# A change to a kernel

A Trainium2 kernel in raw Bass. Each change is traced through the code before it is run; then its result is given, and at the end why.

## The kernel

This version passes the check below. Parts that the changes do not touch are left out, as marked.

~~~python
import numpy as np
import concourse.bass as bass
from concourse import mybir
from concourse.alu_op_type import AluOpType as ALU
from contextlib import ExitStack
P = 128
BLOCKS_PER_GROUP = 4
TABLES = 2
Y_RING = 8
SUM_LAG = 3
NEG_SLOPE = 0.2
LN_EPS = 1e-5
DENOM_EPS = 1e-10
LOWEST = -3.0e38
def build_program(nc, xT, x, src_cols, dst_cols, src_row, dst_row, eT, w_cols,
                  W0, b0, W1, b1, W2, b2, Wg, Wcat, WcatT, a_src, a_dst, out):
    f32, f32r, bf16, i32 = mybir.dt.float32, mybir.dt.float32r, mybir.dt.bfloat16, mybir.dt.int32
    ACT, AX = mybir.ActivationFunctionType, mybir.AxisListType
    D, N = xT.shape
    E = src_row.shape[0]
    H0, H1, OUT = W0.shape[1], W1.shape[1], W2.shape[1]
    HEADS, HD = a_src.shape[0], a_src.shape[1]
    DK = D // P
    NT = -(-N // P)
    NB = -(-E // P)
    NG = -(-NB // BLOCKS_PER_GROUP)
    GE = BLOCKS_PER_GROUP * P
    NPAIR = -(-NB // 2)
# ... lines 29 to 31 left out
    KS = S1[2] + R1
# ... lines 33 to 35 left out
    AW = OUT + 2
    BW = OUT + HEADS
    TR = (NT + 1) * P
    TC = 5
    NC = -(-NT // TC)
    TQ = NT * HEADS
    RQ = 125
    QC = E // RQ
    WB = P
    assert D % P == 0 and N + P <= TR and E % RQ == 0 and TQ <= P and HEADS == 4
    assert 0 < R1 <= 32 and NG <= P and Y_RING % TABLES == 0
    def rows_of_tile(t):
        return min(P, N - t * P)
    def rows_of_block(b):
        return min(P, E - b * P)
    def blocks_of_group(g):
        return range(g * BLOCKS_PER_GROUP, min((g + 1) * BLOCKS_PER_GROUP, NB))
    def blocks_of_pair(q):
        return range(2 * q, min(2 * q + 2, NB))
    def pairs_of_group(g):
        return range(2 * g, min(2 * g + 2, NPAIR))
    def pairs(g):
        return list(pairs_of_group(g)) if 0 <= g < NG else []
    def edges_of_group(g):
        return min(GE, E - g * GE)
    def k1(c):
        return P if c < F1 else R1
    def k2(m):
        return min(K2, H1 - m * K2)
    def same_rows(blocks):
        full = [b for b in blocks if rows_of_block(b) == P]
        return [r for r in (full, [b for b in blocks if rows_of_block(b) < P]) if r]
    ctx = ExitStack()
    with ctx:
        def sb(name, shape, dt=f32, scope=ctx):
            return scope.enter_context(nc.sbuf_tensor(name, shape, dt))
        def sem(name):
            return ctx.enter_context(nc.semaphore(name))
        TA = nc.dram_tensor("TA", [N, H0], f32).ap()
        TB = nc.dram_tensor("TB", [N, H0], f32).ap()
        HT = nc.dram_tensor("HT", [N, OUT], f32).ap()
        RD = nc.dram_tensor("RD", [2, E], bf16).ap()
        accA = [nc.dram_tensor(f"accA{k}", [TR, AW], f32).ap() for k in range(TABLES)]
        accB = nc.dram_tensor("accB", [TR, BW], f32).ap()
# ... lines 80 to 83 left out
        p_f = sb("p_f", [P, 1])
# ... lines 85 to 95 left out
        low_all = sb("low_all", [P, NG])
        dup = sb("dup", [P, NB])
        to_a = sb("to_a", [P, NB], i32)
        to_b = sb("to_b", [P, NG], i32)
# ... lines 100 to 102 left out
        mv = sb("mv", [P, NT, 2])
        std = sb("std", [P, NT])
        rstd = sb("rstd", [P, NT])
        eps = sb("eps", [P, 1])
        zeros = sb("zeros", [P, BW])
# ... lines 108 to 118 left out
        GAR, GBR = 3, 2
# ... lines 120 to 139 left out
        GA = sb("GA", [P, GAR * BLOCKS_PER_GROUP, H0], f32, sa)
        GB = sb("GB", [P, GBR * BLOCKS_PER_GROUP, H0], f32, sa)
# ... lines 142 to 155 left out
        EQR = 3 * BLOCKS_PER_GROUP
# ... lines 157 to 163 left out
        node = sb("node", [P, 2, TQ], f32, sc)
# ... lines 165 to 173 left out
        TSR = 2
        tab = sb("tab", [P, TSR, TABLES, TC, BW], f32, s1)
        XTR = 4
# ... lines 177 to 182 left out
        HGR = 27
        Hg = sb("Hg", [P, HGR * BLOCKS_PER_GROUP, OUT], f32, sc)
        REMG = 2
        rem = sb("rem", [P, 2, 2, REMG * GE], bf16, s2)
        HOTR = 4
# ... lines 188 to 191 left out
        XBR = 3
# ... lines 193 to 198 left out
        bank = [ctx.enter_context(nc.psum_tensor(f"bank{i}", [P, 512], f32)) for i in range(8)]
        PT, PL1, PG, P2, PY = bank[0:2], bank[2:4], bank[4], bank[5], bank[6:8]
        s_const = sem("s_const")
        s_dc = sem("s_dc")
# ... lines 203 to 206 left out
        s_zero = sem("s_zero")
# ... lines 208 to 252 left out
        s_lowp = sem("s_lowp")
        s_lows = sem("s_lows")
# ... lines 255 to 259 left out
        s_mv = sem("s_mv")
        s_std = sem("s_std")
        s_rstd = sem("s_rstd")
# ... lines 263 to 267 left out
        s_H = sem("s_H")
        s_hc = sem("s_hc")
        s_sl = sem("s_sl")
# ... lines 271 to 298 left out
        PARTS = 4
        tiles_per_part = -(-NT // PARTS)
        part_of_tile = [t // tiles_per_part for t in range(NT)]
        def part_cols(i):
            return slice(i * tiles_per_part * P, min((i + 1) * tiles_per_part * P, N))
        def ring_total(ring, slot, n):
            return 16 * len([i for i in range(n) if i % ring == slot])
        def group_arrivals(ring, g):
            return 16 * sum(len(blocks_of_group(i)) for i in range(g % ring, g + 1, ring))
        def wait_stage_n0(eng):
            for k in range(N0R):
                eng.wait_ge(s_ta[k], ring_total(N0R, k, NT))
                eng.wait_ge(s_tb[k], ring_total(N0R, k, NT))
            eng.wait_ge(s_rd, 16)
            eng.wait_ge(s_wl, 4)
        def wait_stage_a(eng):
            for k in range(TABLES):
                eng.wait_ge(s_scA[k], ring_total(TABLES, k, NB))
        def tiles_of_chunk(c):
            return range(c * TC, min((c + 1) * TC, NT))
        def load_tables(eng, tables, width, base):
            for c in range(NC):
                u, tiles = base + c, tiles_of_chunk(c)
                if u >= TSR:
                    eng.wait_ge(s_res, NT * ((u - TSR) // NC) + tiles_of_chunk((u - TSR) % NC)[-1] + 1)
                for k, table in enumerate(tables):
                    eng.dma_start(tab[:, u % TSR, k, 0:len(tiles), 0:width],
                                  table[tiles[0] * P:(tiles[-1] + 1) * P, :].rearrange("(t p) d -> p t d", p=P))\
                       .then_inc(s_tab[u % TSR], 16)
        def chunk_arrivals(u):
            return 16 * sum(TABLES if v < NC else 1 for v in range(u % TSR, u + 1, TSR))
        def if_outside(eng):
            eng.wait_ge(s_b2, B2["outside"])
            return eng.If(eng.value_load(outside[0:1, 0:1], min_val=0, max_val=1))
        block = ctx.enter_context(nc.Block())
        DC, B2 = {}, {}
        @block.vector
        def _(dve):
            dc = [0]
            def const(ins, name=None):
                dc[0] += 1
                ins.then_inc(s_dc, 1)
                dve.wait_ge(s_dc, dc[0])
                DC[name] = dc[0]
            def lo(o, full, hi):
                return dve.tensor_tensor(o, full, hi.bitcast(f32), ALU.subtract)
# ... lines 345 to 394 left out
            def add_rows(g):
                dve.wait_ge(s_ga[g % GAR], group_arrivals(GAR, g))
                dve.wait_ge(s_gb[g % GBR], group_arrivals(GBR, g))
                for run in same_rows(blocks_of_group(g)):
                    n, k = rows_of_block(run[0]), len(run)
                    a, b = run[0] % (GAR * BLOCKS_PER_GROUP), run[0] % (GBR * BLOCKS_PER_GROUP)
                    last = dve.tensor_tensor(GA[0:n, a:a + k, :], GA[0:n, a:a + k, :], GB[0:n, b:b + k, :], ALU.add)
                last.then_inc(s_add, 1)
            def h1_lo(g, c):
                u, n = C1 * g + c, edges_of_group(g)
                dve.wait_ge(s_h1h, u + 1)
                if c < F1:
                    last = lo(h1l[:, g % 2, c, 0:n], h1f[:, c, 0:n], h1h[:, g % 2, c, 0:n])
                else:
                    last = lo(h1s[S1[1]:S1[1] + R1, g % 2, 0:n], h1f[0:R1, c, 0:n], h1s[0:R1, g % 2, 0:n])
                last.then_inc(s_h1l, 1)
            def h2_lo(g, m):
                u, n = C2 * g + m, edges_of_group(g)
                dve.wait_ge(s_h2h, u + 1)
                lo(h2l[0:k2(m), g % 2, m, 0:n], h2f[0:k2(m), m, 0:n], h2h[0:k2(m), g % 2, m, 0:n]).then_inc(s_h2l, 1)
            def edge_lo(g):
                n = edges_of_group(g)
                dve.wait_ge(s_eh, g + 1)
                lo(el[:, g % 2, 0:n], ef[:, g % 2, 0:n], eh[:, g % 2, 0:n]).then_inc(s_el, 1)
            def multiply(q):
                k, n = len(blocks_of_pair(q)), rows_of_block(2 * q)
                dve.wait_ge(s_L2, q + 1)
                dve.wait_ge(s_gate, q + 1)
                if q >= 2:
                    dve.wait_ge(s_ml, q - 1)
                dve.tensor_tensor(mf[0:n, q % 2, 0:k, :].rearrange("p i d -> p (i d)"), P2[0:n, 0:k * OUT],
                                  gate[0:n, q % 2, 0:k, :].rearrange("p i d -> p (i d)"), ALU.mult).then_inc(s_mul, 1)
            def gated_lo(q):
                k, n = len(blocks_of_pair(q)), rows_of_block(2 * q)
                dve.wait_ge(s_mh, q + 1)
                lo(ml[0:n, q % 2, 0:k, 0:OUT], mf[0:n, q % 2, 0:k, :], mh[0:n, q % 2, 0:k, 0:OUT]).then_inc(s_ml, 1)
# ... lines 431 to 460 left out
            for s in range(-2, NG + 1):
# ... lines 462 to 486 left out
                if 0 <= s + 1 < NG:
                    h1_lo(s + 1, 2)
                    h1_lo(s + 1, 3)
            def residual(c, u, width, divide):
                tiles = tiles_of_chunk(c)
                k = len(tiles)
                dve.wait_ge(s_tab[u % TSR], chunk_arrivals(u))
                divide(tab[:, u % TSR, :, 0:k, 0:width], tiles, k, u)
                for t in tiles:
                    n = rows_of_tile(t)
                    dve.wait_ge(s_res, NT * (u // NC) + t + 1)
                    dve.bn_stats(stats[0:n, t, :], xn[0:n, t, :]).then_inc(s_stat, 1)
                for t in tiles:
                    n = rows_of_tile(t)
                    dve.wait_ge(s_stat, NT * (u // NC) + t + 1)
                    dve.bn_aggr(mv[0:n, t, :], stats[0:n, t, :]).then_inc(s_mv, 1)
            def mean(rows, tiles, k, u):
                t0 = tiles[0]
                dve.tensor_tensor(rows[:, 0], rows[:, 0], rows[:, 1], ALU.add).then_inc(s_sum, 1)
                dve.wait_ge(s_sum, u + 1)
                dve.tensor_scalar(cden[:, t0:t0 + k, 0:1], rows[:, 0, :, OUT:OUT + 1], 1.0, None, ALU.max)\
                    .then_inc(s_cden, 1)
                dve.wait_ge(s_cden, u + 1)
                dve.reciprocal(cinv[:, t0:t0 + k, 0:1], cden[:, t0:t0 + k, 0:1]).then_inc(s_cinv, 1)
                dve.wait_ge(s_cinv, u + 1)
                for j, t in enumerate(tiles):
                    n = rows_of_tile(t)
                    dve.scalar_tensor_tensor(xn[0:n, t, :], rows[0:n, 0, j, 0:OUT], cinv[0:n, t, 0:1],
                                             xn[0:n, t, :], ALU.mult, ALU.add).then_inc(s_res, 1)
            def attention(rows, tiles, k, u):
                t0 = tiles[0]
                dve.tensor_scalar(cden[:, t0:t0 + k, :], rows[:, 0, :, OUT:BW], DENOM_EPS, None, ALU.add)\
                    .then_inc(s_cden, 1)
                dve.wait_ge(s_cden, u + 1)
                dve.reciprocal(cinv[:, t0:t0 + k, :], cden[:, t0:t0 + k, :]).then_inc(s_cinv, 1)
                dve.wait_ge(s_cinv, u + 1)
                heads = rows[:, 0, :, 0:OUT].rearrange("p t (h d) -> p t h d", d=HD)
                dve.tensor_tensor(heads, heads, cinv[:, t0:t0 + k, :].unsqueeze(3).to_broadcast([P, k, HEADS, HD]),
                                  ALU.mult).then_inc(s_att, 1)
                dve.wait_ge(s_att, u - NC + 1)
                for j, t in enumerate(tiles):
                    n = rows_of_tile(t)
                    dve.tensor_tensor(xn[0:n, t, :], xn[0:n, t, :], rows[0:n, 0, j, 0:OUT], ALU.add).then_inc(s_res, 1)
            def normalise(base):
                dve.wait_ge(s_std, base // NT + 1)
                dve.reciprocal(rstd[:, :], std[:, :]).then_inc(s_rstd, 1)
                dve.wait_ge(s_rstd, base // NT + 1)
                for t in range(NT):
                    n = rows_of_tile(t)
                    dve.tensor_scalar(xn[0:n, t, :], xn[0:n, t, :], mv[0:n, t, 0:1], rstd[0:n, t:t + 1],
                                      ALU.subtract, ALU.mult).then_inc(s_x1, 1)
            def node_scores(t):
                n = rows_of_tile(t)
                dve.wait_ge(s_H, t + 1)
                dve.tensor_copy(node[0:n, :, t * HEADS:(t + 1) * HEADS],
                                bank[t % 4][0:n, OUT:OUT + 2 * HEADS].rearrange("p (s h) -> p s h", h=HEADS))\
                    .then_inc(s_sl, 1)
            whole, rest = E // GE, E % GE
            if rest:
                const(dve.tensor_reduce(low_g[0:NG, 0:1], dst_g[0:NG, 0:rest], AX.X, ALU.min))
                const(dve.tensor_reduce(low_g[0:whole, 1:2], dst_g[0:whole, rest:GE], AX.X, ALU.min))
                const(dve.tensor_tensor(low_g[0:whole, 0:1], low_g[0:whole, 0:1], low_g[0:whole, 1:2], ALU.min))
            else:
                const(dve.tensor_reduce(low_g[:, 0:1], dst_g[:, :], AX.X, ALU.min))
            wait_stage_a(dve)
            dve.tensor_scalar(low_row[:, :], iota_row[0:NG, :], 0.0, low_g[:, 0:1], ALU.mult, ALU.add).then_inc(s_low, 1)
            const(dve.memset(ablk[:, :, :], 0.0), "ablk")
            const(dve.memset(node[:, :, :], 0.0))
            dve.wait_ge(s_xn, 48)
            for c in range(NC):
                residual(c, c, AW, mean)
            dve.wait_ge(s_lowp, 1)
            dve.tensor_copy(low_all[:, :], bank[1][:, 0:NG]).then_inc(s_lows, 1)
            dve.wait_ge(s_lows, 1)
            dve.tensor_scalar(to_b[:, :], low_all[:, :], p_f[:, :], None, ALU.add).then_inc(s_lows, 1)
            for g0, g1 in ((0, NB // BLOCKS_PER_GROUP), (NB // BLOCKS_PER_GROUP, NG)):
                b0_, k = g0 * BLOCKS_PER_GROUP, min(BLOCKS_PER_GROUP, NB - g0 * BLOCKS_PER_GROUP)
                if g1 > g0:
                    v = slice(b0_, b0_ + (g1 - g0) * k)
                    const(dve.tensor_tensor(dst_rel[:, v].rearrange("p (g k) -> p g k", k=k),
                                            dst_f[:, v].rearrange("p (g k) -> p g k", k=k),
                                            low_all[:, g0:g1].unsqueeze(2).to_broadcast([P, g1 - g0, k]),
                                            ALU.subtract))
            normalise(0)
            for t in range(NT):
                node_scores(t)
            dve.wait_ge(s_sl, NT)
            const(dve.tensor_copy(node_p[:, 0], node[:, :, :]))
            const(dve.tensor_tensor(node_rest[:, :, :], node[:, :, :], node_p[:, 0], ALU.subtract))
            const(dve.tensor_copy(node_p[:, 1], node_rest[:, :, :]))
            const(dve.tensor_tensor(node_p[:, 2], node_rest[:, :, :], node_p[:, 1], ALU.subtract), "node")
            def one_hot(g):
                i, n = g // REMG, edges_of_group(g)
                if g % REMG == 0:
                    dve.wait_ge(s_rem[i % 2], 16 * (i // 2 + 1))
                if g >= HOTR:
                    dve.wait_ge(s_O, g - HOTR + 1)
                a = (g % REMG) * GE
                for side in range(2):
                    dve.tensor_scalar(hot[:, g % HOTR, side, 0:n], rem[:, i % 2, side, a:a + n], p_f[:, :], None,
                                      ALU.is_equal).then_inc(s_hot, 1)
            def own_tile(g):
                if g >= 2:
                    dve.wait_ge(s_pick, 2 * (g - 1))
                for run in same_rows(blocks_of_group(g)):
                    n, b, k = rows_of_block(run[0]), run[0], len(run)
                    j = b % BLOCKS_PER_GROUP
                    last = dve.tensor_tensor(
                        own[0:n, g % 2, 2 * j:2 * (j + k), :], tile_row[0:n, :].unsqueeze(1).to_broadcast([n, 2 * k, NT]),
                        tile_c[0:n, b:b + k, :].rearrange("p b s -> p (b s)").unsqueeze(2).to_broadcast([n, 2 * k, NT]),
                        ALU.is_equal)
                last.then_inc(s_own, 1)
# ... lines 599 to 613 left out
            def edge_scores(g):
                dve.wait_ge(s_pick, 2 * g + 2)
                for run in same_rows(blocks_of_group(g)):
                    n, b, k = rows_of_block(run[0]), run[0], len(run)
                    j = b % BLOCKS_PER_GROUP
                    last = dve.tensor_reduce(score[0:n, b:b + k, :],
                                             picked[0:n, g % 2, j:j + k, :].rearrange("p b (u h) -> p b h u", h=HEADS),
                                             AX.X, ALU.add)
                last.then_inc(s_sc, 1)
# ... lines 623 to 631 left out
            b2 = [0]
            def step(ins, name=None):
                b2[0] += 1
                ins.then_inc(s_b2, 1)
                dve.wait_ge(s_b2, b2[0])
                B2[name] = b2[0]
# ... lines 638 to 654 left out
            step(dve.tensor_scalar(outside[:, :], top_all[0:1, 1:2], float(WB), None, ALU.is_ge), "outside")
            def weigh(o, rows, weights, n, k):
                return dve.tensor_tensor(o.rearrange("p k (h d) -> p k h d", d=HD),
                                         rows.rearrange("p k (h d) -> p k h d", d=HD),
                                         weights.unsqueeze(3).to_broadcast([n, k, HEADS, HD]), ALU.mult)
# ... lines 660 to 677 left out
            with if_outside(dve):
# ... lines 679 to 687 left out
                for b in range(NB):
# ... lines 689 to 704 left out
                    dve.wait_ge(s_utof, 2 * b + 2)
                    dve.tensor_scalar(to_u[0:n, :], to_f[0:n, 1:2], trash[0:n, :], None, ALU.add).then_inc(s_uto, 1)
                    dve.wait_ge(s_uto, b + 1)
                    dve.wait_ge(s_ug, 16 * (b + 1))
                    dve.tensor_copy(xb[0:n, 0, 0, OUT:BW], score[0:n, b, :])
                    weigh(xb[0:n, 0, 0:1, 0:OUT], Hg[0:n, 0:1, :], score[0:n, b:b + 1, :], n, 1).then_inc(s_ux, 1)
            for c in range(NC):
                residual(c, NC + c, BW, attention)
            normalise(NT)
        @block.sync
        def _(sp):
            sp.dma_start(W0f[:, :, :], W0.rearrange("(k p) n -> p k n", p=P)).then_inc(s_w0, 16)
            for i in range(PARTS):
                sp.dma_start(xTf[:, :, part_cols(i)],
                             xT[:, part_cols(i)].rearrange("(k p) n -> p k n", p=P)).then_inc(s_ldx[i], 16)
# ... lines 720 to 732 left out
                sp.dma_start(W2f[0:k2(m), m, :], W2[m * K2:m * K2 + k2(m), :]).then_inc(s_ldw, 16)
                sp.dma_start(b1c[0:k2(m), m:m + 1],
                             b1[m * K2:m * K2 + k2(m)].rearrange("(p a) -> p a", a=1)).then_inc(s_ldw, 16)
            sp.dma_start(W2f[k2(C2 - 1):k2(C2 - 1) + 1, C2 - 1, :],
                         b2.rearrange("(a n) -> a n", a=1)).then_inc(s_ldw, 16)
            sp.dma_start(Wgf[:, :], Wg).then_inc(s_ldw, 16)
            def clear(table, width):
                sp.dma_start(table.rearrange("(t p) d -> p t d", p=P),
                             zeros[:, 0:width].unsqueeze(1).to_broadcast([P, TR // P, width])).then_inc(s_zero, 16)
            sp.wait_ge(s_dc, DC["zeros"])
            for table in accA:
                clear(table, AW)
            for t in range(NT):
                n = rows_of_tile(t)
                sp.wait_ge(s_n0a, t + 1)
                sp.dma_start(TA[t * P:t * P + n, :], stA[0:n, t % N0R, :]).then_inc(s_ta[t % N0R], 16)
                sp.wait_ge(s_n0b, t + 1)
                sp.dma_start(TB[t * P:t * P + n, :], stB[0:n, t % N0R, :]).then_inc(s_tb[t % N0R], 16)
            sp.wait_ge(s_dc, DC["rem"])
            sp.dma_start(RD.rearrange("k (p j) -> p k j", p=RQ), rem_b[:, :, :]).then_inc(s_rd, 16)
            wait_stage_n0(sp)
            for g in range(NG):
                n = edges_of_group(g)
                if g >= 2:
                    sp.wait_ge(s_eh, g - 1)
                    sp.wait_ge(s_el, g - 1)
                sp.dma_start(ef[:, g % 2, 0:n], eT[:, g * GE:g * GE + n]).then_inc(s_e[g % 2], 16)
                if g >= 2:
                    sp.wait_ge(s_dup, g * BLOCKS_PER_GROUP - BLOCKS_PER_GROUP)
                sp.dma_start(bcast_i[:, g % 2, 0:n],
                             src_row[g * GE:g * GE + n].partition_broadcast(P)).then_inc(s_bc[g % 2], 16)
                if g == 8:
                    clear(accB, BW)
                if g == 4:
                    full = (N // P) * P
                    sp.dma_start(xn[:, 0:N // P, :], x[0:full, :].rearrange("(t p) d -> p t d", p=P)).then_inc(s_xn, 16)
                    sp.dma_start(xn[0:N - full, N // P, :], x[full:N, :]).then_inc(s_xn, 16)
                    sp.dma_start(w_c[:, :], w_cols).then_inc(s_xn, 16)
            wait_stage_a(sp)
            sp.dma_start(Wc[:, :, 0:OUT], Wcat.rearrange("(k p) n -> p k n", p=P)).then_inc(s_ldc, 16)
            sp.dma_start(WcT[:, :, :], WcatT.rearrange("(k p) n -> p k n", p=P)).then_inc(s_ldc, 16)
            sp.wait_ge(s_dc, DC["ablk"])
            for h in range(HEADS):
                k, r = divmod(h * HD, P)
                sp.dma_start(ablk[r:r + HD, k, h:h + 1], a_src[h, :, :]).then_inc(s_ldc, 16)
                sp.dma_start(ablk[r:r + HD, k, HEADS + h:HEADS + h + 1], a_dst[h, :, :]).then_inc(s_ldc, 16)
            load_tables(sp, accA, AW, 0)
            for t in range(NT):
                n = rows_of_tile(t)
                sp.wait_ge(s_hc, t + 1)
                sp.dma_start(HT[t * P:t * P + n, :], hst[0:n, t % 4, :]).then_inc(s_ht[t % 4], 16)
            for i in range(0, -(-NG // REMG)):
                a, n = i * REMG * GE, min(REMG * GE, E - i * REMG * GE)
# ... lines 786 to 792 left out
                    n = rows_of_block(b)
                    if b >= 1:
                        sp.wait_ge(s_udup, b)
                    sp.dma_start(bcast_i[:, 0, 0:n], dst_row[b * P:b * P + n].partition_broadcast(P)).then_inc(s_ubc, 16)
                sp.wait_ge(s_us, 16 * NB)
            sp.wait_ge(s_scB, 16 * NG)
            load_tables(sp, [accB], BW, NC)
            for t in range(NT):
                n = rows_of_tile(t)
                sp.wait_ge(s_x1, NT + t + 1)
                sp.dma_start(out[t * P:t * P + n, :], xn[0:n, t, :]).then_inc(s_out, 16)
            sp.wait_ge(s_out, 16 * NT)
        @block.gpsimd
        def _(pool):
            pool.iota(iota_i[:, :], pattern=[[1, P]], base=0, channel_multiplier=0).then_inc(s_const, 1)
            pool.iota(p_i[:, :], pattern=[[0, 1]], base=0, channel_multiplier=1).then_inc(s_const, 1)
            wait_stage_n0(pool)
            def add_to_table(table, rows, sums):
                return pool.indirect_dma_start(
                    out=table, out_offset=bass.IndirectOffsetOnAxis(ap=rows, axis=0), in_=sums, in_offset=None,
                    bounds_check=TR - 1, oob_is_err=True, compute_op=ALU.add)
            def gather_a(b, g):
                n = rows_of_block(b)
                pool.indirect_dma_start(
                    out=GA[0:n, b % (GAR * BLOCKS_PER_GROUP), :], out_offset=None, in_=TA,
                    in_offset=bass.IndirectOffsetOnAxis(ap=src_c[0:n, b:b + 1], axis=0)).then_inc(s_ga[g % GAR], 16)
            def gather_b(b, g):
                n = rows_of_block(b)
                pool.indirect_dma_start(
                    out=GB[0:n, b % (GBR * BLOCKS_PER_GROUP), :], out_offset=None, in_=TB,
                    in_offset=bass.IndirectOffsetOnAxis(ap=dst_c[0:n, b:b + 1], axis=0)).then_inc(s_gb[g % GBR], 16)
            def scatter_a(b):
                n = rows_of_block(b)
                pool.wait_ge(s_Yc, b + 1)
                if b >= TABLES:
                    pool.wait_ge(s_scA[b % TABLES], 16 * (b // TABLES))
                add_to_table(accA[b % TABLES], to_a[0:n, b:b + 1], ystage[0:n, b % Y_RING, 0:AW])\
                    .then_inc(s_scA[b % TABLES], 16)
            for s in range(-3, NG + SUM_LAG):
                ahead, behind = s + 3, s - SUM_LAG
                if behind == 0:
                    pool.wait_ge(s_zero, 16 * TABLES)
                for j in range(BLOCKS_PER_GROUP):
                    if 0 <= ahead < NG and j < len(blocks_of_group(ahead)):
                        if j == 0 and ahead >= GAR:
                            pool.wait_ge(s_T, C1 * (ahead - GAR + 1))
                        if j == 0 and ahead >= GBR:
                            pool.wait_ge(s_add, ahead - GBR + 1)
                        gather_a(blocks_of_group(ahead)[j], ahead)
                        gather_b(blocks_of_group(ahead)[j], ahead)
                    if 0 <= behind < NG and j < len(blocks_of_group(behind)):
                        if j == 0:
                            pool.wait_ge(s_to, behind + 1)
                        scatter_a(blocks_of_group(behind)[j])
            def gather_h_rows(b, slot, landed):
                n = rows_of_block(b)
                pool.indirect_dma_start(
                    out=Hg[0:n, slot, :], out_offset=None, in_=HT,
                    in_offset=bass.IndirectOffsetOnAxis(ap=src_c[0:n, b:b + 1], axis=0)).then_inc(landed, 16)
            def gather_h(g):
                if g >= HGR:
                    pool.wait_ge(s_xb, g - HGR + 1)
                for b in blocks_of_group(g):
                    gather_h_rows(b, b % (HGR * BLOCKS_PER_GROUP), s_hg[g % HGR])
            def scatter_b(g):
                pool.wait_ge(s_YBc, g + 1)
                if g >= 1:
                    pool.wait_ge(s_scB, 16 * g)
                add_to_table(accB, to_b[:, g:g + 1], ystage[:, g % Y_RING, :]).then_inc(s_scB, 16)
            for k in range(4):
                pool.wait_ge(s_ht[k], ring_total(4, k, NT))
            for g in range(min(HGR, NG)):
                gather_h(g)
            pool.wait_ge(s_b2, B2["top"])
            pool.partition_all_reduce(top_all[:, :], top[:, :], P, bass.bass_isa.ReduceOp.max).then_inc(s_top, 1)
            pool.wait_ge(s_lows, 2)
            pool.wait_ge(s_zero, 16 * (TABLES + 1))
            for g in range(NG + 2):
                if HGR <= g + HGR - 2 < NG:
                    gather_h(g + HGR - 2)
                if g >= 2:
                    scatter_b(g - 2)
            with if_outside(pool):
                pool.wait_ge(s_scB, 16 * NG)
                for b in range(NB):
                    n = rows_of_block(b)
                    if b >= 1:
                        pool.wait_ge(s_ux, b)
                    else:
                        pool.wait_ge(s_xb, NG)
                    gather_h_rows(b, 0, s_ug)
                    pool.wait_ge(s_uto, b + 1)
                    pool.wait_ge(s_uy, b + 1)
                    if b >= 1:
                        pool.wait_ge(s_us, 16 * b)
                    add_to_table(accB, to_u[0:n, :], ystage[0:n, 0, :]).then_inc(s_us, 16)
        @block.tensor
        def _(pe):
            def split_product(o, lh, ll, rh, rl, first, last):
                pe.matmul(o, lh, rh, start=first, stop=False)
                pe.matmul(o, lh, rl, start=False, stop=False)
                return pe.matmul(o, ll, rh, start=False, stop=last)
            pe.wait_ge(s_wl, 1)
            for t in range(NT):
                n = rows_of_tile(t)
                pe.wait_ge(s_xl, part_of_tile[t] + 1)
                for half in range(2):
                    u = 2 * t + half
                    if u >= 8:
                        pe.wait_ge(s_n0a if half == 0 else s_n0b, t - 3)
                    o = bank[u % 8][0:n, 0:H0]
                    for k in range(DK):
# ... lines 905 to 908 left out
            def transpose_chunk(g, c):
                u = C1 * g + c
                if c == 0:
                    pe.wait_ge(s_add, g + 1)
                if u >= 2:
                    pe.wait_ge(s_tanh1, u - 1)
                for j, b in enumerate(blocks_of_group(g)):
                    n = rows_of_block(b)
                    last = pe.transpose(PT[u % 2][0:k1(c), j * P:j * P + n],
                                        GA[0:n, b % (GAR * BLOCKS_PER_GROUP), c * P:c * P + k1(c)],
                                        ident[0:n, 0:n])
                last.then_inc(s_T, 1)
# ... lines 921 to 934 left out
            def gate_pair(g, q):
                pe.wait_ge(s_el, g + 1)
                if q >= 1:
                    pe.wait_ge(s_gate, q)
                for i, b in enumerate(blocks_of_pair(q)):
                    n, a = rows_of_block(b), (b - g * BLOCKS_PER_GROUP) * P
                    last = split_product(PG[0:n, i * OUT:(i + 1) * OUT], eh[:, g % 2, a:a + n],
                                         el[:, g % 2, a:a + n], Wgh[:, :], Wgl[:, :], True, True)
                last.then_inc(s_G, 1)
# ... lines 944 to 956 left out
            def block_sums(b):
                n, q = rows_of_block(b), b // 2
                pe.wait_ge(s_ml, q + 1)
                pe.wait_ge(s_eq, b + 1)
                if b >= 2:
                    pe.wait_ge(s_Yc, b - 1)
                o = PY[b % 2][0:n, 0:AW]
                pe.matmul(o, eqA[0:n, b % EQR, 0:n], mh[0:n, q % 2, b % 2, :], start=True, stop=False)
                pe.matmul(o, eqA[0:n, b % EQR, 0:n], ml[0:n, q % 2, b % 2, :], start=False, stop=True)\
                    .then_inc(s_Y, 1)
# ... lines 967 to 970 left out
            def pair_sums(g, i):
                for q in pairs(g)[i:i + 1]:
                    for b in blocks_of_pair(q):
                        block_sums(b)
# ... lines 975 to 1006 left out
            def x1_transposes(t):
                n = rows_of_tile(t)
                pe.wait_ge(s_x1, t + 1)
                if t >= 4:
                    pe.wait_ge(s_x1c, t - 3)
                for k in range(DK):
                    last = pe.transpose(bank[4 + t % 4][:, k * P:k * P + n], xn[0:n, t, k * P:(k + 1) * P],
                                        ident[0:n, 0:n])
                last.then_inc(s_x1t, 1)
            def node_products(t):
                n = rows_of_tile(t)
                pe.wait_ge(s_x1c, t + 1)
                if t >= 4:
                    pe.wait_ge(s_hc, t - 3)
                for k in range(DK):
                    last = pe.matmul(bank[t % 4][0:n, 0:OUT + 2 * HEADS], x1T[:, t % XTR, k, 0:n], Wc[:, k, :],
                                     start=k == 0, stop=k == DK - 1)
                last.then_inc(s_H, 1)
# ... lines 1025 to 1066 left out
        def rows_copy(act, copy, t):
            n = rows_of_tile(t)
            act.wait_ge(s_H, t + 1)
            act.wait_ge(s_sl, t + 1)
            if t >= 4:
                act.wait_ge(s_ht[t % 4], 16 * (t // 4))
            copy(hst[0:n, t % 4, :], bank[t % 4][0:n, 0:OUT]).then_inc(s_hc, 1)
        @block.scalar
        def _(act):
            def copy(o, i):
                return act.activation(o, i, ACT.Copy)
# ... lines 1078 to 1093 left out
            for t in range(NT):
                n = rows_of_tile(t)
                act.wait_ge(s_n0, 2 * t + 2)
                if t >= N0R:
                    act.wait_ge(s_tb[t % N0R], 16 * (t // N0R))
                copy(stB[0:n, t % N0R, :], bank[(2 * t + 1) % 8][0:n, 0:H0]).then_inc(s_n0b, 1)
            def tanh1(g, c):
                u, n = C1 * g + c, edges_of_group(g)
                act.wait_ge(s_T, u + 1)
                if g >= 1:
                    act.wait_ge(s_h1l, u - C1 + 1)
                act.activation(h1f[0:k1(c), c, 0:n], PT[u % 2][0:k1(c), 0:n], ACT.Tanh).then_inc(s_tanh1, 1)
            def h1_hi(g, c):
                u, n = C1 * g + c, edges_of_group(g)
                act.wait_ge(s_tanh1, u + 1)
                if g >= 2:
                    act.wait_ge(s_L1, C2 * (g - 1))
                if c < F1:
                    last = copy(h1h[:, g % 2, c, 0:n], h1f[:, c, 0:n])
                else:
                    for r in (S1[0], S1[2]):
                        last = copy(h1s[r:r + R1, g % 2, 0:n], h1f[0:R1, c, 0:n])
                last.then_inc(s_h1h, 1)
            def h1_chunks(g, chunks):
                for c in chunks:
                    tanh1(g, c)
                for c in chunks:
                    h1_hi(g, c)
            def tanh2(g, m):
                u, n = C2 * g + m, edges_of_group(g)
                act.wait_ge(s_L1, u + 1)
                if g >= 1:
                    act.wait_ge(s_h2l, u - C2 + 1)
                act.activation(h2f[0:k2(m), m, 0:n], PL1[u % 2][0:k2(m), 0:n], ACT.Tanh,
                               bias=b1c[0:k2(m), m:m + 1]).then_inc(s_tanh2, 1)
                act.wait_ge(s_tanh2, u + 1)
                if g >= 2:
                    act.wait_ge(s_L2, 2 * (g - 1))
                copy(h2h[0:k2(m), g % 2, m, 0:n], h2f[0:k2(m), m, 0:n]).then_inc(s_h2h, 1)
            def edge_hi(g):
                n = edges_of_group(g)
                act.wait_ge(s_e[g % 2], 16 * (g // 2 + 1))
                if g >= 2:
                    act.wait_ge(s_G, 2 * (g - 1))
                copy(eh[:, g % 2, 0:n], ef[:, g % 2, 0:n]).then_inc(s_eh, 1)
            def gate_copy(q):
                act.wait_ge(s_G, q + 1)
                if q >= 2:
                    act.wait_ge(s_mul, q - 1)
                k, n = len(blocks_of_pair(q)), rows_of_block(2 * q)
                copy(gate[0:n, q % 2, 0:k, :].rearrange("p i d -> p (i d)"), PG[0:n, 0:k * OUT]).then_inc(s_gate, 1)
            def gated_hi(q):
                act.wait_ge(s_mul, q + 1)
                if q >= 2:
                    act.wait_ge(s_Y, 2 * (q - 1))
                k, n = len(blocks_of_pair(q)), rows_of_block(2 * q)
                copy(mh[0:n, q % 2, 0:k, 0:OUT], mf[0:n, q % 2, 0:k, :]).then_inc(s_mh, 1)
            def sums_copy(b, banks, width, done, landed, tables, copied):
                n = rows_of_block(b)
                act.wait_ge(done, b + 1)
                if b >= Y_RING:
                    act.wait_ge(landed[b % tables], 16 * ((b - Y_RING) // tables + 1))
                copy(ystage[0:n, b % Y_RING, 0:width], banks[b % len(banks)][0:n, 0:width]).then_inc(copied, 1)
            wait_stage_n0(act)
            act.wait_ge(s_dc, DC["ones"])
            def pair_copies(g, i):
                for q in pairs(g)[i:i + 1]:
                    for b in blocks_of_pair(q):
                        sums_copy(b, PY, AW, s_Y, s_scA, TABLES, s_Yc)
# ... lines 1163 to 1180 left out
                if s + 1 < NG:
                    h1_chunks(s + 1, (2, 3))
            wait_stage_a(act)
            act.wait_ge(s_wa, 1)
            copy(Wc[:, :, OUT:OUT + 2 * HEADS],
                 bank[0][:, 0:DK * 8].rearrange("p (i c) -> p i c", c=8)).then_inc(s_wac, 1)
            act.wait_ge(s_mv, NT)
            act.wait_ge(s_dc, DC["eps"])
            act.activation(std[:, :], mv[:, :, 1], ACT.Sqrt, bias=eps[:, :]).then_inc(s_std, 1)
            for t in range(NT):
                n = rows_of_tile(t)
                act.wait_ge(s_x1t, t + 1)
                if t >= XTR:
                    act.wait_ge(s_H, t - XTR + 1)
                copy(x1T[:, t % XTR, :, 0:n],
                     bank[4 + t % 4][:, 0:DK * P].rearrange("p (k r) -> p k r", r=P)[:, :, 0:n]).then_inc(s_x1c, 1)
                if t >= 2:
                    rows_copy(act, copy, t - 2)
            rows_copy(act, copy, NT - 2)
            rows_copy(act, copy, NT - 1)
            act.wait_ge(s_b2, B2["neg"])
            act.activation(score2[:, :, :], score[:, :, :], ACT.Exp, bias=neg_top[:, :]).then_inc(s_ex, 1)
            act.wait_ge(s_ex, 1)
            for g in range(NG + 2):
# ... lines 1205 to 1211 left out
                if g >= 2:
                    w = g - 2
                    act.wait_ge(s_YB, w + 1)
                    if w == 0:
                        for k in range(TABLES):
                            act.wait_ge(s_scA[k], ring_total(TABLES, k, NB))
                    if w >= Y_RING:
                        act.wait_ge(s_scB, 16 * (w - Y_RING + 1))
                    copy(ystage[:, w % Y_RING, :], bank[w % 8][:, 0:BW]).then_inc(s_YBc, 1)
            with if_outside(act):
                act.wait_ge(s_scB, 16 * NG)
                for b in range(NB):
                    n = rows_of_block(b)
                    act.wait_ge(s_up, b + 1)
                    if b >= 1:
                        act.wait_ge(s_us, 16 * b)
                    copy(ystage[0:n, 0, :], bank[0][0:n, 0:BW]).then_inc(s_uy, 1)
            act.wait_ge(s_mv, 2 * NT)
            act.activation(std[:, :], mv[:, :, 1], ACT.Sqrt, bias=eps[:, :]).then_inc(s_std, 1)
_INS = ["xT", "x", "src_cols", "dst_cols", "src_row", "dst_row", "eT", "w_cols", "W0", "b0", "W1", "b1",
        "W2", "b2", "Wg", "Wcat", "WcatT", "a_src", "a_dst"]
def kernel(x, src, dst, edge_attr_128, edge_weight, L0_gnn_W0, L0_gnn_b0, L0_gnn_W1, L0_gnn_b1, L0_gnn_W2,
           L0_gnn_b2, L0_gnn_Wg, L1_gnn_W, L1_gnn_a_src, L1_gnn_a_dst):
    import concourse.bacc as bacc
    from concourse.bass_utils import run_bass_kernel_spmd
    def columns(v):
        v = np.asarray(v)
        full = np.zeros(-(-v.shape[0] // P) * P, v.dtype)
        full[:v.shape[0]] = v
        return full.reshape(-1, P).T
    W = np.asarray(L1_gnn_W)
    Wcat = W.transpose(1, 0, 2).reshape(W.shape[1], -1)
    laid = dict(
        xT=np.asarray(x).T, x=x, src_cols=columns(src), dst_cols=columns(dst), src_row=src, dst_row=dst,
        eT=np.asarray(edge_attr_128).T, w_cols=columns(edge_weight), W0=L0_gnn_W0, b0=L0_gnn_b0,
        W1=L0_gnn_W1, b1=L0_gnn_b1, W2=L0_gnn_W2, b2=L0_gnn_b2, Wg=L0_gnn_Wg, Wcat=Wcat, WcatT=Wcat.T,
        a_src=L1_gnn_a_src, a_dst=L1_gnn_a_dst)
    nc = bacc.Bacc("TRN2", target_bir_lowering=False, num_devices=1)
    arrays, args = {}, []
    for name in _INS:
        a = np.ascontiguousarray(laid[name])
        arrays[f"in_{name}"] = a
        args.append(nc.dram_tensor(f"in_{name}", a.shape, mybir.dt.from_np(a.dtype), kind="ExternalInput").ap())
    args.append(nc.dram_tensor("out_0", np.asarray(x).shape, mybir.dt.float32, kind="ExternalOutput").ap())
    build_program(nc, *args)
    r = run_bass_kernel_spmd(nc, [arrays], core_ids=[0])
    return r.results[0]["out_0"]
~~~

## The check

Each version is built for the chip and then run in the instruction-level simulator with its race detector on. The run must end, and the outputs must be finite and agree with the reference within bounds. A version can fail by a data race, a semaphore race, a deadlock, NaN or inf, wrong values, a read of memory that it has not written, or a refusal by the build. The simulator fills memory that was never written with NaN and refuses most reads of bytes that still belong to an earlier tile.

## Change 1, to the kernel above

~~~diff
--- before.py
+++ after.py
@@ -316,8 +316,8 @@
                 eng.wait_ge(s_scA[k], ring_total(TABLES, k, NB))
         def tiles_of_chunk(c):
             return range(c * TC, min((c + 1) * TC, NT))
-        def load_tables(eng, tables, width, base):
-            for c in range(NC):
+        def load_tables(eng, tables, width, base, chunks):
+            for c in chunks:
                 u, tiles = base + c, tiles_of_chunk(c)
                 if u >= TSR:
                     eng.wait_ge(s_res, NT * ((u - TSR) // NC) + tiles_of_chunk((u - TSR) % NC)[-1] + 1)
@@ -527,20 +527,23 @@
                 for j, t in enumerate(tiles):
                     n = rows_of_tile(t)
                     dve.tensor_tensor(xn[0:n, t, :], xn[0:n, t, :], rows[0:n, 0, j, 0:OUT], ALU.add).then_inc(s_res, 1)
-            def normalise(base):
-                dve.wait_ge(s_std, base // NT + 1)
-                dve.reciprocal(rstd[:, :], std[:, :]).then_inc(s_rstd, 1)
-                dve.wait_ge(s_rstd, base // NT + 1)
-                for t in range(NT):
+            def normalise(c, u):
+                tiles = tiles_of_chunk(c)
+                v = slice(tiles[0], tiles[-1] + 1)
+                dve.wait_ge(s_std, u + 1)
+                dve.reciprocal(rstd[:, v], std[:, v]).then_inc(s_rstd, 1)
+                dve.wait_ge(s_rstd, u + 1)
+                for t in tiles:
                     n = rows_of_tile(t)
                     dve.tensor_scalar(xn[0:n, t, :], xn[0:n, t, :], mv[0:n, t, 0:1], rstd[0:n, t:t + 1],
                                       ALU.subtract, ALU.mult).then_inc(s_x1, 1)
-            def node_scores(t):
-                n = rows_of_tile(t)
-                dve.wait_ge(s_H, t + 1)
-                dve.tensor_copy(node[0:n, :, t * HEADS:(t + 1) * HEADS],
-                                bank[t % 4][0:n, OUT:OUT + 2 * HEADS].rearrange("p (s h) -> p s h", h=HEADS))\
-                    .then_inc(s_sl, 1)
+            def node_scores(c):
+                for t in tiles_of_chunk(c):
+                    n = rows_of_tile(t)
+                    dve.wait_ge(s_H, t + 1)
+                    dve.tensor_copy(node[0:n, :, t * HEADS:(t + 1) * HEADS],
+                                    bank[t % 4][0:n, OUT:OUT + 2 * HEADS].rearrange("p (s h) -> p s h", h=HEADS))\
+                        .then_inc(s_sl, 1)
             whole, rest = E // GE, E % GE
             if rest:
                 const(dve.tensor_reduce(low_g[0:NG, 0:1], dst_g[0:NG, 0:rest], AX.X, ALU.min))
@@ -555,10 +558,18 @@
             dve.wait_ge(s_xn, 48)
             for c in range(NC):
                 residual(c, c, AW, mean)
-            dve.wait_ge(s_lowp, 1)
-            dve.tensor_copy(low_all[:, :], bank[1][:, 0:NG]).then_inc(s_lows, 1)
-            dve.wait_ge(s_lows, 1)
-            dve.tensor_scalar(to_b[:, :], low_all[:, :], p_f[:, :], None, ALU.add).then_inc(s_lows, 1)
+                if c == 0:
+                    dve.wait_ge(s_lowp, 1)
+                    dve.tensor_copy(low_all[:, :], bank[1][:, 0:NG]).then_inc(s_lows, 1)
+                    dve.wait_ge(s_lows, 1)
+                    dve.tensor_scalar(to_b[:, :], low_all[:, :], p_f[:, :], None, ALU.add).then_inc(s_lows, 1)
+                if c >= 1:
+                    normalise(c - 1, c - 1)
+                if c >= 2:
+                    node_scores(c - 2)
+            normalise(NC - 1, NC - 1)
+            node_scores(NC - 2)
+            node_scores(NC - 1)
             for g0, g1 in ((0, NB // BLOCKS_PER_GROUP), (NB // BLOCKS_PER_GROUP, NG)):
                 b0_, k = g0 * BLOCKS_PER_GROUP, min(BLOCKS_PER_GROUP, NB - g0 * BLOCKS_PER_GROUP)
                 if g1 > g0:
@@ -567,9 +578,6 @@
                                             dst_f[:, v].rearrange("p (g k) -> p g k", k=k),
                                             low_all[:, g0:g1].unsqueeze(2).to_broadcast([P, g1 - g0, k]),
                                             ALU.subtract))
-            normalise(0)
-            for t in range(NT):
-                node_scores(t)
             dve.wait_ge(s_sl, NT)
             const(dve.tensor_copy(node_p[:, 0], node[:, :, :]))
             const(dve.tensor_tensor(node_rest[:, :, :], node[:, :, :], node_p[:, 0], ALU.subtract))
@@ -710,7 +718,9 @@
                     weigh(xb[0:n, 0, 0:1, 0:OUT], Hg[0:n, 0:1, :], score[0:n, b:b + 1, :], n, 1).then_inc(s_ux, 1)
             for c in range(NC):
                 residual(c, NC + c, BW, attention)
-            normalise(NT)
+                if c >= 1:
+                    normalise(c - 1, NC + c - 1)
+            normalise(NC - 1, 2 * NC - 1)
         @block.sync
         def _(sp):
             sp.dma_start(W0f[:, :, :], W0.rearrange("(k p) n -> p k n", p=P)).then_inc(s_w0, 16)
@@ -736,12 +746,6 @@
             sp.dma_start(W2f[k2(C2 - 1):k2(C2 - 1) + 1, C2 - 1, :],
                          b2.rearrange("(a n) -> a n", a=1)).then_inc(s_ldw, 16)
             sp.dma_start(Wgf[:, :], Wg).then_inc(s_ldw, 16)
-            def clear(table, width):
-                sp.dma_start(table.rearrange("(t p) d -> p t d", p=P),
-                             zeros[:, 0:width].unsqueeze(1).to_broadcast([P, TR // P, width])).then_inc(s_zero, 16)
-            sp.wait_ge(s_dc, DC["zeros"])
-            for table in accA:
-                clear(table, AW)
             for t in range(NT):
                 n = rows_of_tile(t)
                 sp.wait_ge(s_n0a, t + 1)
@@ -751,6 +755,12 @@
             sp.wait_ge(s_dc, DC["rem"])
             sp.dma_start(RD.rearrange("k (p j) -> p k j", p=RQ), rem_b[:, :, :]).then_inc(s_rd, 16)
             wait_stage_n0(sp)
+            def clear(table, width, half):
+                rows = TR // P // 2
+                tiles = slice(0, rows) if half == 0 else slice(rows, TR // P)
+                k = tiles.stop - tiles.start
+                sp.dma_start(table[tiles.start * P:tiles.stop * P, :].rearrange("(t p) d -> p t d", p=P),
+                             zeros[:, 0:width].unsqueeze(1).to_broadcast([P, k, width])).then_inc(s_zero, 16)
             for g in range(NG):
                 n = edges_of_group(g)
                 if g >= 2:
@@ -761,14 +771,17 @@
                     sp.wait_ge(s_dup, g * BLOCKS_PER_GROUP - BLOCKS_PER_GROUP)
                 sp.dma_start(bcast_i[:, g % 2, 0:n],
                              src_row[g * GE:g * GE + n].partition_broadcast(P)).then_inc(s_bc[g % 2], 16)
-                if g == 8:
-                    clear(accB, BW)
-                if g == 4:
+                for table, width in {2: [(t, AW) for t in accA], 8: [(accB, BW)]}.get(g, []):
+                    clear(table, width, 0)
+                for table, width in {3: [(t, AW) for t in accA], 9: [(accB, BW)]}.get(g, []):
+                    clear(table, width, 1)
+                if g == 6:
                     full = (N // P) * P
                     sp.dma_start(xn[:, 0:N // P, :], x[0:full, :].rearrange("(t p) d -> p t d", p=P)).then_inc(s_xn, 16)
                     sp.dma_start(xn[0:N - full, N // P, :], x[full:N, :]).then_inc(s_xn, 16)
                     sp.dma_start(w_c[:, :], w_cols).then_inc(s_xn, 16)
             wait_stage_a(sp)
+            load_tables(sp, accA, AW, 0, range(TSR))
             sp.dma_start(Wc[:, :, 0:OUT], Wcat.rearrange("(k p) n -> p k n", p=P)).then_inc(s_ldc, 16)
             sp.dma_start(WcT[:, :, :], WcatT.rearrange("(k p) n -> p k n", p=P)).then_inc(s_ldc, 16)
             sp.wait_ge(s_dc, DC["ablk"])
@@ -776,7 +789,7 @@
                 k, r = divmod(h * HD, P)
                 sp.dma_start(ablk[r:r + HD, k, h:h + 1], a_src[h, :, :]).then_inc(s_ldc, 16)
                 sp.dma_start(ablk[r:r + HD, k, HEADS + h:HEADS + h + 1], a_dst[h, :, :]).then_inc(s_ldc, 16)
-            load_tables(sp, accA, AW, 0)
+            load_tables(sp, accA, AW, 0, range(TSR, NC))
             for t in range(NT):
                 n = rows_of_tile(t)
                 sp.wait_ge(s_hc, t + 1)
@@ -796,7 +809,7 @@
                     sp.dma_start(bcast_i[:, 0, 0:n], dst_row[b * P:b * P + n].partition_broadcast(P)).then_inc(s_ubc, 16)
                 sp.wait_ge(s_us, 16 * NB)
             sp.wait_ge(s_scB, 16 * NG)
-            load_tables(sp, [accB], BW, NC)
+            load_tables(sp, [accB], BW, NC, range(NC))
             for t in range(NT):
                 n = rows_of_tile(t)
                 sp.wait_ge(s_x1, NT + t + 1)
@@ -831,7 +844,7 @@
             for s in range(-3, NG + SUM_LAG):
                 ahead, behind = s + 3, s - SUM_LAG
                 if behind == 0:
-                    pool.wait_ge(s_zero, 16 * TABLES)
+                    pool.wait_ge(s_zero, 32 * TABLES)
                 for j in range(BLOCKS_PER_GROUP):
                     if 0 <= ahead < NG and j < len(blocks_of_group(ahead)):
                         if j == 0 and ahead >= GAR:
@@ -866,7 +879,7 @@
             pool.wait_ge(s_b2, B2["top"])
             pool.partition_all_reduce(top_all[:, :], top[:, :], P, bass.bass_isa.ReduceOp.max).then_inc(s_top, 1)
             pool.wait_ge(s_lows, 2)
-            pool.wait_ge(s_zero, 16 * (TABLES + 1))
+            pool.wait_ge(s_zero, 32 * (TABLES + 1))
             for g in range(NG + 2):
                 if HGR <= g + HGR - 2 < NG:
                     gather_h(g + HGR - 2)
@@ -1184,10 +1197,16 @@
             act.wait_ge(s_wa, 1)
             copy(Wc[:, :, OUT:OUT + 2 * HEADS],
                  bank[0][:, 0:DK * 8].rearrange("p (i c) -> p i c", c=8)).then_inc(s_wac, 1)
-            act.wait_ge(s_mv, NT)
             act.wait_ge(s_dc, DC["eps"])
-            act.activation(std[:, :], mv[:, :, 1], ACT.Sqrt, bias=eps[:, :]).then_inc(s_std, 1)
+            def deviations(c, u):
+                tiles = tiles_of_chunk(c)
+                v = slice(tiles[0], tiles[-1] + 1)
+                act.wait_ge(s_mv, NT * (u // NC) + tiles[-1] + 1)
+                act.activation(std[:, v], mv[:, v, 1], ACT.Sqrt, bias=eps[:, :]).then_inc(s_std, 1)
+            deviations(0, 0)
             for t in range(NT):
+                if t % TC == 0 and t // TC + 1 < NC:
+                    deviations(t // TC + 1, t // TC + 1)
                 n = rows_of_tile(t)
                 act.wait_ge(s_x1t, t + 1)
                 if t >= XTR:
@@ -1226,8 +1245,8 @@
                     if b >= 1:
                         act.wait_ge(s_us, 16 * b)
                     copy(ystage[0:n, 0, :], bank[0][0:n, 0:BW]).then_inc(s_uy, 1)
-            act.wait_ge(s_mv, 2 * NT)
-            act.activation(std[:, :], mv[:, :, 1], ACT.Sqrt, bias=eps[:, :]).then_inc(s_std, 1)
+            for c in range(NC):
+                deviations(c, NC + c)
 _INS = ["xT", "x", "src_cols", "dst_cols", "src_row", "dst_row", "eT", "w_cols", "W0", "b0", "W1", "b1",
         "W2", "b2", "Wg", "Wcat", "WcatT", "a_src", "a_dst"]
 def kernel(x, src, dst, edge_attr_128, edge_weight, L0_gnn_W0, L0_gnn_b0, L0_gnn_W1, L0_gnn_b1, L0_gnn_W2,
~~~

### Trace

1. Hunks in order.
- `load_tables` takes `chunks` (tab, s_tab, s_res).
- `normalise(c, u)` works per chunk (std, rstd, mv, xn, s_std, s_rstd, s_x1). `node_scores(c)` loops over a chunk (node, banks 0 to 3, s_H, s_sl).
- Layer one on DVE interleaves `residual`, `normalise` and `node_scores`. The low_all copy (bank 1, s_lows) moves behind chunk 0, and dst_rel moves behind the node scores.
- Layer two interleaves `normalise` with `residual`.
- On SP the accA clears, with their wait on `DC["zeros"]`, leave the start. `clear` gets halves, issued at g = 2, 3 (accA) and g = 8, 9 (accB). The xn and w_c loads move from g = 4 to g = 6.
- Table chunks 0 and 1 load before Wc, WcT and ablk; later chunks keep their old place.
- Pool waits on s_zero become 64 and 96.
- ACT gets `deviations(c, u)`, per chunk, inside the x1T loop and at the end.

2. Clears, coverage and counts. `rows = TR // P // 2`. With 17 tiles the halves are 0:8 and 8:17, and `k` follows each slice, so source and target shapes agree and every row is cleared. accA gets 2 tables times 2 halves, 4 DMAs, 64 = `32 * TABLES`. accB adds 2, giving 96 = `32 * (TABLES + 1)`. The Trainium skill says that only the full count of a DMA semaphore means that the data landed, and both waits ask for the full sum. This presumes NG above 9; HGR = 27 beside `if g >= HGR` suggests that it is larger.

3. Can accB's clears at g = 8 meet the wait for 64 before accA's do? They belong to the same SP trip as the earlier accB clear, and the pool wait is still at `behind == 0`, before gathers of group 6. SP at g = 8 needs s_eh at 7 and s_dup at 28, whose issuing lines are partly left out (equality). The accA clears are now later, but the order between the pool's wait and trip g = 8 is not altered by any hunk.

4. Who now orders the zeros memset before the clears? The wait on `DC["zeros"]` is gone. At g = 2 SP waits `s_el >= 1`, incremented by DVE's `edge_lo(0)`, which waits on s_eh. That comes from `edge_hi(0)`, waiting on s_e[0], whose DMA SP issues in this loop. In the passing version that DMA followed SP's wait on zeros, so zeros must precede `edge_lo(0)` in DVE's order, else that version would stall. `const` waits for its own completion. Thus `sp.wait_ge(s_el, g - 1)` closes it.

5. Could the late clears stall the pipeline? At s = 3 the pool waits for 64, so SP must reach g = 3: s_eh 2, s_el 2, s_dup 8, all for groups 0 and 1. What is held up by missing scatters is `sums_copy` at `b >= Y_RING`, block 8, in group 2. `block_sums(4)` needs s_eq 5, so equality of group 1 comes ahead of that. The pool has already gathered through group 5 subject to s_add. No cycle appears in the printed waits.

6. xn and w_c at g = 6. The DVE waits `s_xn, 48` before any residual. SP does not wait on a user of xn. Another reader of w_c is not printed. A later write cannot be earlier than a previous occupant's last read. No fault here.

7. Early table load. `tab` lies in scope s1, probably over stage-a memory. Formerly `sp.wait_ge(s_dc, DC["ablk"])` stood in front, proving that the DVE loop was over. Now only `wait_stage_a(sp)` does. Every accA scatter landed means that all s_Yc, all block_sums, all mh, ml and eqA, hence all gate, h1, h2 and GA reads, are done, since each feeds a scatter. What remains is the DVE tail: low_g and dst_g reductions, which no accA scatter needs. Where dst_g lives is left out. low_row is written only after `wait_stage_a(dve)`, and dst_g is read before it. Wc was already loaded by SP at this very point without the ablk wait. A residual risk stays over the layout.

8. Table slots. u = 0, 1 need no wait. u = 2 waits s_res for chunk 0's last tile, 5, and u = 3 waits 10. `chunk_arrivals(2)` = 64 on slot 0, issued after DVE consumed 32. The split keeps u in order.

9. DVE and ACT cross-waits, with NT = 16, NC = 4 (5, 5, 5, 1) as a trial size. DVE: residual 0, low_all, residual 1, normalise 0, residual 2, normalise 1, scores 0, residual 3, normalise 2, scores 1, normalise 3, scores 2, scores 3. ACT: deviations 0; at t = 0 deviations 1 (s_mv 10, from residual 1, before normalise 1); at t = 5 deviations 2; at t = 10 deviations 3.
- normalise 0 needs s_std 1, and ACT gives it after s_mv 5.
- At t = 2 ACT waits s_sl 1: scores 0, after residual 2 and normalise 1, which need only std 1. It proceeds.
- scores 0 ends with s_H 5: node_products(4) needs x1c 5 and hc 1. ACT reaches t = 4 needing s_sl 3. Proceeds.
- At t = 5 deviations 2 needs s_mv 15, produced before scores 0.
- scores 1 ends with s_H 10, needing hc 6, so `rows_copy(5)` at t = 7, needing s_sl 6. Proceeds.
- At t = 10 deviations 3 needs s_mv 16, from residual 3, before scores 1. normalise 3 then gets s_std 4.
PE transposes running a few tiles ahead find s_x1 from the next chunk, normalised before these scores.

10. SP's place in that chain. HT stores follow all table loads, and `rows_copy(4)` waits s_ht[0]. The last load waits on residual NC - 3. For NC = 4 that is chunk 1, done early. With NC = 7 residual 4 would follow scores 1, whose node_products(8) needs hc 5, hence s_ht: a cycle. `TQ <= P` permits NT up to 32, so NC = 7 is allowed, but the size is not printed. For NC up to 6 residual 3 follows only scores 0, needing hc 1: no cycle.

11. Read after write on DVE. The skill warns that DRAIN does not make a same-engine dependency safe. mv to normalise passes s_mv, ACT, `s_std >= u + 1`; rstd passes s_rstd u + 1; xn passes s_res before bn_stats, then s_stat. One increment per chunk on s_std and s_rstd matches u = 0 to 2*NC - 1.

12. PSUM. low_all is read from bank 1 before normalise 0, thus before any s_x1 and any node_products(1). The Wc copy from bank 0 precedes ACT's first x1T copy. DVE and ACT reads of bank t % 4 are separated by `act.wait_ge(s_sl, t + 1)`, and PE reuses it after s_hc. No two engines meet in a bank.

13. dst_rel moved later: low_all was confirmed by `s_lows >= 1`; `const` numbering keeps its order, and ablk and node's memset stay ahead. to_b still gives s_lows 2 to the pool.

14. Layer two. `deviations(c, NC + c)` waits NT + tiles[-1] + 1, and std's earlier readers are far behind. Sqrt reads all 128 partitions of mv including the short last tile, the same bytes as the whole-array form read. SP's output waits `NT + t + 1` on s_x1 in tile order. Holds.

15. Weighing: no printed line produces a fault at moderate NC. The riskiest new access is the write of tab before the ablk wait, closed by `wait_stage_a(sp)` for everything that feeds a scatter; the layout and a size of NC = 7 are the doubts. The forecast is that the version passes.

Verdict before the run: it passes the check (chance of passing: 79 in 100).

### Result

The version passed the check.

## Why change 1 passed

A near version deadlocked:

~~~text
DeadlockException: Deadlock detected!
simulate(): machine quiescent with 20 timeline(s) still parked — deadlock:
  core 0 I-14131: parked on SemWait { wait: SyncWait { sync_type: semaphore, id: 184, ant_name: Some("s_hc"), wait_mode: sem_ge_imm, wait_value: Some(1), wait_reg: None }, receive_overhead_ns: 0 }
  core 0 I-19740: parked on SemWait { wait: SyncWait { sync_type: semaphore, id: 186, ant_name: Some("s_ht0"), wait_mode: sem_ge_imm, wait_value: Some(112), wait_reg: None }, receive_overhead_ns: 8 }
[cut]
~~~

From that version to this one:

~~~diff
--- before.py
+++ after.py
@@ -538,10 +538,11 @@
                     dve.tensor_scalar(xn[0:n, t, :], xn[0:n, t, :], mv[0:n, t, 0:1], rstd[0:n, t:t + 1],
                                       ALU.subtract, ALU.mult).then_inc(s_x1, 1)
-            def node_scores(t):
-                n = rows_of_tile(t)
-                dve.wait_ge(s_H, t + 1)
-                dve.tensor_copy(node[0:n, :, t * HEADS:(t + 1) * HEADS],
-                                bank[t % 4][0:n, OUT:OUT + 2 * HEADS].rearrange("p (s h) -> p s h", h=HEADS))\
-                    .then_inc(s_sl, 1)
+            def node_scores(c):
+                for t in tiles_of_chunk(c):
+                    n = rows_of_tile(t)
+                    dve.wait_ge(s_H, t + 1)
+                    dve.tensor_copy(node[0:n, :, t * HEADS:(t + 1) * HEADS],
+                                    bank[t % 4][0:n, OUT:OUT + 2 * HEADS].rearrange("p (s h) -> p s h", h=HEADS))\
+                        .then_inc(s_sl, 1)
             whole, rest = E // GE, E % GE
             if rest:
@@ -558,11 +559,16 @@
             for c in range(NC):
                 residual(c, c, AW, mean)
+                if c == 0:
+                    dve.wait_ge(s_lowp, 1)
+                    dve.tensor_copy(low_all[:, :], bank[1][:, 0:NG]).then_inc(s_lows, 1)
+                    dve.wait_ge(s_lows, 1)
+                    dve.tensor_scalar(to_b[:, :], low_all[:, :], p_f[:, :], None, ALU.add).then_inc(s_lows, 1)
                 if c >= 1:
                     normalise(c - 1, c - 1)
+                if c >= 2:
+                    node_scores(c - 2)
             normalise(NC - 1, NC - 1)
-            dve.wait_ge(s_lowp, 1)
-            dve.tensor_copy(low_all[:, :], bank[1][:, 0:NG]).then_inc(s_lows, 1)
-            dve.wait_ge(s_lows, 1)
-            dve.tensor_scalar(to_b[:, :], low_all[:, :], p_f[:, :], None, ALU.add).then_inc(s_lows, 1)
+            node_scores(NC - 2)
+            node_scores(NC - 1)
             for g0, g1 in ((0, NB // BLOCKS_PER_GROUP), (NB // BLOCKS_PER_GROUP, NG)):
                 b0_, k = g0 * BLOCKS_PER_GROUP, min(BLOCKS_PER_GROUP, NB - g0 * BLOCKS_PER_GROUP)
@@ -573,6 +579,4 @@
                                             low_all[:, g0:g1].unsqueeze(2).to_broadcast([P, g1 - g0, k]),
                                             ALU.subtract))
-            for t in range(NT):
-                node_scores(t)
             dve.wait_ge(s_sl, NT)
             const(dve.tensor_copy(node_p[:, 0], node[:, :, :]))
~~~

The weak place is the ring between DVE and ACT in layer one. ACT's `deviations(2, 2)` comes at t = 5, behind `rows_copy(0)` at t = 2, which waits `act.wait_ge(s_sl, t + 1)`. DVE alone raises s_sl, in `node_scores`. The lines that keep the order are `if c == 0:` with the low_all copy, since PE waits for s_lows 1 before its first x1 transpose, and `if c >= 2:` with `node_scores(c - 2)`: scores of chunk 0 need only s_std 2, which ACT gives at t = 0.

In the near version all scores stood after `normalise(NC - 1, NC - 1)`. DVE then waits in normalise 2 for s_std 3, while ACT at t = 0 waits for s_x1t 1, and PE, before its first x1 transpose, waits for s_lows 1, which DVE raises only after `normalise(NC - 1, NC - 1)`. No `rows_copy` runs, so s_hc stays 0. That matches the message: a wait for s_hc 1 (SP's first HT store) and the pool's wait for s_ht0 112. The two ACT and DVE waits are not in the printed part. The rule comes from the code: each queue runs in order, and these waits, PE's for s_lows 1 among them, closed a cycle.

The low_all move matters too: PE waits for s_lows 1 before its first x1 transpose, and `node_products(1)` writes `bank[1]`. In this version low_all is copied after residual 0, before any s_x1. The near version's late read of that bank was not run to that point.

On a chip. No chip run of this version is shown, and a pass in the simulator leaves that open.

The trace in hindsight. The forecast was right. Step 9 decided it, by following s_std, s_sl, s_H and s_hc around; step 12 closed the bank 1 read.

One false count, in step 9: scores 0 come "after residual 2 and normalise 1, which need only std 1". Normalise 1 waits s_std 2; `deviations(1, 1)` at t = 0 supplies it, so the conclusion stands.

The 112 in the message is seven stores in ring slot 0, so NT is 25 to 28 and NC is 5 or 6, not step 9's trial of 4. Step 10's doubt about NC = 7 therefore falls away for this input, and its argument up to 6 applies. Step 7 rested on an unprinted layout, and steps 3 and 5 partly on the left-out equality; the pass settles these for the simulator only.

To carry over. When a whole-array stage between two engines is cut into chunks, list each queue's waits in order and check that no chunk's request sits behind a wait that only a later piece of the other queue can meet. Check also that a bank read once protected by the old order still precedes the writer that is now released early.
